# A change to a kernel

A Trainium2 kernel in raw Bass. Each change is traced through the code before it is run; then its result is given, and at the end why.

## The kernel

This version passes the check below. Parts that the changes do not touch are left out, as marked.

~~~python
from contextlib import ExitStack
import numpy as np
import concourse.bass as bass
from concourse import mybir
F32 = mybir.dt.float32
BF16 = mybir.dt.bfloat16
U32 = mybir.dt.uint32
ACT = mybir.ActivationFunctionType
ALU = mybir.AluOpType
AX = mybir.AxisListType.X
ds = bass.ds
P = 128
B, S, D = 2, 512, 256
N = B * S
NT = N // P
ST = S // P
KT = D // P
LN_EPS, HEAD_EPS = 1e-5, 1e-6
H, KV, HD = 16, 4, 128
# ... lines 20 to 23 left out
BCOLS = (BH + 2 * BKV) * BD
SPLITS = 8
E, TOPK, F, CAP, SF = 64, 4, 64, 32, 512
SLOTS = E * CAP
# ... lines 28 to 41 stand in the diff
        def sem(name):
            return ctx.enter_context(nc.semaphore(name))
        ps = ctx.enter_context(nc.psum_tensor("ps", [P, 8, 512], F32))
        wide = ps[:, 4:7, :].rearrange("p a b -> p (a b)")
        x = sb("x_res", [P, NT, D])
        xn = sb("xn", [P, NT, D])
        xnT = sb("xnT", [P, KT, N])
        ident = sb("ident", [P, P])
        identb = sb("identb", [P, P], BF16)
# ... lines 51 to 84 left out
        probs = sb("probs", [P, WIDE], F32, in_a)
        oA = sb("oA", [P, ST, HD], F32, in_a)
        in_a.close()
        low = ExitStack()
        lg = sb("lg", [P, NT, E], F32, low)
        lb = sb("lb", [P, NT, E], F32, low)
        ex = sb("ex", [P, NT, E], F32, low)
        hot = sb("hot", [P, TOPK, NT, E], F32, low)
        prod = sb("prod", [P, TOPK, NT, E], F32, low)
        chosen = sb("chosen", [P, NT, E], BF16, low)
        top = sb("top", [P, NT, 8], F32, low)
        topi = sb("topi", [P, NT, 8], U32, low)
        rmax = sb("rmax", [P, NT], F32, low)
        rz = sb("rz", [P, 2, NT], F32, low)
        expert = sb("expert", [P, TOPK, NT], F32, low)
# ... lines 100 to 116 stand in the diff
        bqs = sb("b_qs", [P, 2, BH, SPLITS, BD], BF16, low)
        bks = sb("b_ks", [P, 2, BKV, SPLITS, BD], BF16, low)
        bqT = sb("b_qT", [P, BH, S], BF16, low)
        bkT = sb("b_kT", [P, BKV, S], BF16, low)
        bv = sb("b_v", [P, ST, BKV, 32], F32, low)
        bvc = sb("b_vc", [P, ST, 32], F32, low)
# ... lines 123 to 131 left out
        boT = xn[:].rearrange("p n d -> p (n d)").rearrange("p (k s) -> p k s", s=S)
        sb("low_area", [P, LOW])
        wd = sb("w_down", [P, E // 2, D])
        wsg = sb("w_sgate", [P, KT, SF])
        wsu = sb("w_sup", [P, KT, SF])
        wsd = sb("w_sdown", [P, FT, D])
# ... lines 138 to 143 stand in the diff
        wgu = sb("w_gateup", [P, KT, E, 2 * F])
        wb = sb("w_bqkv", [P, KT, BCOLS])
        wob = sb("w_bo", [P, BKV, D])
# ... lines 147 to 153 stand in the diff
        ld_wq = [sem(f"ld_wq{i}") for i in range(2)]
        ld_wo = sem("ld_wo")
        half_ready = sem("half_ready")
        ln_stats = sem("ln_stats")
# ... lines 158 to 160 left out
        xn_ready = sem("xn_ready")
# ... lines 162 to 183 left out
        max_done = sem("max_done")
# ... lines 185 to 191 left out
        oT_done = sem("oT_done")
        wo_mm = sem("wo_mm")
        x_added = sem("x_added")
        stored = sem("stored")
# ... lines 196 to 203 stand in the diff
        ex_done = sem("ex_done")
        chosen_done = sem("chosen_done")
        pos_mm = sem("pos_mm")
        slots_ready = sem("slots_ready")
        sh_mm = sem("sh_mm")
        sh_act = sem("sh_act")
        sh_up = sem("sh_up")
# ... lines 211 to 218 stand in the diff
        gact_done = sem("gact_done")
        hg_done = sem("hg_done")
        hg_turned = sem("hg_turned")
        hgT_done = sem("hgT_done")
        dn_mm = sem("dn_mm")
        yg_done = sem("yg_done")
        y_out = [sem(f"y_out{i}") for i in range(2)]
        rows_in = [sem(f"rows_in{i}") for i in range(2)]
        mixed = sem("mixed")
        ld_b = sem("ld_b")
        ld_bw = sem("ld_bw")
# ... lines 230 to 252 left out
        TILES, HEADS = 2 * KV * ST, 2 * KV * REP
# ... lines 254 to 263 left out
        def small_steps(eng, b, body):
            for u in range(6):
                body(b * BH + u, u)
            with eng.Fori(0, BKV - 2) as i:
                for c in range(4):
                    body(i * 4 + (b * BH + 6 + c), 6 + c, i)
# ... lines 270 to 275 stand in the diff
        def key_head(r, i):
            return r // 4 if i is None else i + r // 4
        def group_of(r, i):
# ... lines 279 to 281 left out
        def _(sp):
            sp.dma_start(x[:, 0:ST, :], t["x"][0].rearrange("(n p) d -> p n d", p=P)).then_inc(ld_x[0], 16)
            sp.dma_start(x[:, ST:NT, :], t["x"][1].rearrange("(n p) d -> p n d", p=P)).then_inc(ld_x[1], 16)
            sp.dma_start(ident[:], t["ident"]).then_inc(ld_const, 16)
            sp.dma_start(cosf[:], t["cosf"]).then_inc(ld_const, 16)
            sp.dma_start(sinf[:], t["sinf"]).then_inc(ld_const, 16)
            sp.dma_start(nvec[:], t["nvec"]).then_inc(ld_const, 16)
            sp.dma_start(identb[:], t["identb"]).then_inc(ld_const, 16)
            sp.dma_start(maskb[:], t["maskb"]).then_inc(ld_const, 16)
            for g in range(KV):
                if g >= 2:
                    sp.wait_ge(gate_mm, 8 * (g - 1))
# ... lines 294 to 328 stand in the diff
        def _(pool):
            pool.memset(half[:], -0.5).then_inc(half_ready, 1)
            pool.wait_ge(half_ready, 1)
# ... lines 332 to 335 left out
            def step(s, r, i=None):
                if r < TILES:
# ... lines 338 to 340 left out
                    pool.tensor_tensor(hnm[:], hneg[:], hrs[:], ALU.mult).then_inc(head_rs, 1)
# ... lines 342 to 345 left out
                    pool.tensor_tensor(ma[:, 0:REP], nq[:, 0:REP], rotA[:, 0, n:n + 1].broadcast_to([P, REP, HD]),
                                       ALU.mult).then_inc(rotA_done, 1)
                    pool.tensor_tensor(ma[:, REP], nq[:, REP], rotA[:, 1, n], ALU.mult).then_inc(rotA_done, 1)
            pool.wait_ge(tab_ready, 1)
            steps(pool, step)
            def small_heads():
                layernorm(2)
                pool.memset(bv[:], 0.0).then_inc(bv_zero, 1)
                pool.wait_ge(ld_b, 3 * 16)
                for q in range(NT // 2):
                    pool.wait_ge(b_qkv, q + 1)
                    if q > 0:
                        pool.wait_ge(b_rot, q)
                    for n in range(2):
                        for c, (at, w) in enumerate(((0, QW), (QW, KW))):
                            heads = lambda v: v.rearrange("p (h d) -> p h d", d=BD)
                            tile = (q % 2) * 2 + n
                            pool.tensor_tensor(heads(bt1[:, 2 * at + n * w:2 * at + (n + 1) * w]), heads(bqkv[:, tile, at:at + w]),
                                               bcos[:, tile, c:c + 1].broadcast_to([P, w // BD, BD]), ALU.mult).then_inc(b_cosp, 1)
            def experts(l):
                def hidden(c):
                    pool.wait_ge(sh_act, l * 8 + c + 1)
                    pool.wait_ge(sh_up, l * 8 + c + 1)
                    at = hsh[:, c % FT, (c // FT) * S:(c // FT + 1) * S]
# ... lines 370 to 394 stand in the diff
                    for j in range(TOPK):
                        pool.indirect_dma_start(
# ... lines 397 to 408 stand in the diff
                for c in range(NT // 2):
                    act.wait_ge(xn_turned, r * NT + 2 * c + 2)
                    nc.scalar.copy(xnT[:, :, c * 2 * P:(c + 1) * 2 * P].rearrange("p k (n q) -> p n k q", n=2),
                                   ps[:, c, :].rearrange("p (n k q) -> p n k q", n=2, k=KT)).then_inc(xnT_ready, 1)
            xnT_copies(0)
            for c in range(2):
                act.wait_ge(tab_turned, c + 1)
                nc.scalar.copy(biasT[:, c], ps[:, 4 + c, :]).then_inc(tab_ready, 1)
            def step(s, r, i=None):
# ... lines 418 to 439 left out
                if r < TILES:
# ... lines 441 to 443 left out
                    nc.scalar.copy(vA[:, st, n], ps[:, 1, KC:2 * KC]).then_inc(v_done, 1)
# ... lines 445 to 449 left out
                if r >= REP and r < LAST - 1:
                    act.wait_ge(p_turned, s - REP + 1)
                    for a, b in ((0, S), (S, 2 * S), (2 * S, WIDE)):
                        nc.scalar.copy(pT[:, a:b], wide[:, a:b]).then_inc(pT_done, 1)
                if r >= REP + 1:
# ... lines 455 to 459 left out
                    nc.scalar.copy(dst.rearrange("p a b -> p (a b)"), ps[:, 7, :]).then_inc(oT_done, 1)
            steps(act, step)
            def small_heads():
                xnT_copies(2)
                act.wait_ge(bv_zero, 1)
                def step(s, r, i=None):
                    if r < BH:
                        if r >= 2:
                            act.wait_ge(b_pturned, s - 1)
                        kp = r % 2
                        banks = bank_set(r)
                        for bank, tiles in enumerate(IN_BANK):
                            act.wait_ge(b_max, s * NB + bank + 1)
                            for i4 in tiles:
                                at = SCORE_AT[i4]
                                op = nc.scalar.activation(bp[:, kp, at:at + (i4 + 1) * P], banks[:, at:at + (i4 + 1) * P],
                                                          ACT.Exp, bias=negmax[:, kp, i4:i4 + 1],
                                                          accum_out=sums[:, kp, i4:i4 + 1])
                            op.then_inc(b_exp, 1)
                    if 1 <= r <= BH:
                        act.wait_ge(b_pturned, s)
                        banks = bank_set(r - 1)
                        for a, z in ((0, S), (S, 2 * S), (2 * S, WIDE)):
                            nc.scalar.copy(bpT[:, (r - 1) % 4, a:z], banks[:, a:z]).then_inc(b_pT, 1)
                    if r >= 5 and (r - 2) % 4 == 3:
                        g = key_head(r - 5, i)
                        act.wait_ge(b_pv, g + (b * BKV + 1))
                        dst = boT[:, g] if i is None else boT[:, ds(g, 1)].rearrange("p a b -> p (a b)")
                        nc.scalar.copy(dst, ps[:, 3, :]).then_inc(b_oT, 1)
                for b in range(B):
                    for q in range(2 * b, 2 * b + 2):
                        act.wait_ge(b_qkv, q + 1)
                        n = (q % 2) * 2
                        nc.scalar.copy(bv[:, n:n + 2, :, 0:BD], bqkv[:, n:n + 2, QW + KW:]
                                       .rearrange("p n (h d) -> p n h d", d=BD)).then_inc(b_v, 1)
                    for n in range(ST):
                        act.wait_ge(b_turned, b * ST + n + 1)
                        banks = TURN_BANKS[n % 2]
                        for c in range(2):
                            nc.scalar.copy(bqT[:, 8 * c:8 * c + 8, n * P:(n + 1) * P],
                                           ps[:, banks[c], :].bitcast(BF16).rearrange("p (h q) -> p h q", q=P)).then_inc(b_qkT, 1)
                        nc.scalar.copy(bkT[:, :, n * P:(n + 1) * P],
                                       ps[:, banks[2], 0:2 * P].bitcast(BF16).rearrange("p (h q) -> p h q", q=P)).then_inc(b_qkT, 1)
                    small_steps(act, b, step)
            def experts(l):
                xnT_copies(2 * l + 1)
                act.wait_ge(shifted, l + 1)
                nc.scalar.activation(ex[:], lg[:], ACT.Exp).then_inc(ex_done, 1)
                for c in range(8):
                    act.wait_ge(sh_mm, (l * 8 + c + 1) * 2 - 1)
# ... lines 510 to 538 stand in the diff
                for n in range(NT):
                    if r == 0 and n % ST == 0:
                        dve.wait_ge(ld_x[n // ST], 16)
                    if r > 0:
                        dve.wait_ge(x_added, (r - 1) * NT + n + 1)
# ... lines 544 to 548 left out
                dve.tensor_scalar(ln_ve[:], ln_mv[:, :, 1], LN_EPS, None, ALU.add).then_inc(ln_var, 1)
                dve.wait_ge(ln_rstd, r + 1)
                for n in range(NT):
                    dve.tensor_scalar(xn[:, n], x[:, n], ln_mv[:, n, 0:1], ln_rs[:, n:n + 1], ALU.subtract,
                                      ALU.mult).then_inc(xn_ready, 1)
            layernorm(0)
            dve.wait_ge(ld_const, 6 * 16)
            dve.tensor_scalar(nvec[:, 0:2], nvec[:, 0:2], HD ** -0.5, None, ALU.mult).then_inc(tab_step, 1)
# ... lines 557 to 562 left out
            done = 1
            for c in range(2):
                w, b = nvec[:, 2 * c], nvec[:, 2 * c + 1]
                dve.tensor_tensor(halves(rotA[:, c]), halves(cosf[:]), over_tiles(w), ALU.mult).then_inc(tab_step, 1)
                dve.tensor_tensor(halves(rotB[:, c]), halves(sinf[:]), over_tiles(w, True), ALU.mult).then_inc(tab_step, 1)
# ... lines 568 to 570 left out
                dve.tensor_tensor(halves(ta), halves(cosf[:]), over_tiles(b), ALU.mult).then_inc(tab_step, 1)
                dve.tensor_tensor(halves(tb), halves(sinf[:]), over_tiles(b, True), ALU.mult).then_inc(tab_step, 1)
                done += 4
                dve.wait_ge(tab_step, done)
                dve.tensor_tensor(ta, ta, tb, ALU.add).then_inc(tab_step, 1)
                done += 1
            def step(s, r, i=None):
                if 1 <= r <= TILES:
# ... lines 579 to 583 left out
                    dve.tensor_tensor(qT[:, st, :, n * P:(n + 1) * P], ps[:, 3, :].rearrange("p (h q) -> p h q", h=REP),
                                      biasT[:, 0:1, n * P:(n + 1) * P].broadcast_to([P, REP, P]), ALU.add).then_inc(qkT_done, 1)
                    dve.tensor_tensor(kT[:, st, n * P:(n + 1) * P], ps[:, 2, 0:P], biasT[:, 1, n * P:(n + 1) * P],
                                      ALU.add).then_inc(qkT_done, 1)
# ... lines 588 to 646 left out
            def small_heads():
# ... lines 648 to 677 left out
                for b in range(B):
# ... lines 679 to 685 left out
                    for q in range(2 * b, 2 * b + 2):
# ... lines 687 to 689 left out
                        for n in range(2):
                            for c, (at, w) in enumerate(((0, QW), (QW, KW))):
                                heads = lambda v: v.rearrange("p (h u d) -> p h u d", u=2, d=BD // 2)
                                tile = (q % 2) * 2 + n
                                dve.tensor_tensor(heads(bt2[:, 2 * at + n * w:2 * at + (n + 1) * w]),
                                                  heads(bqkv[:, tile, at:at + w])[:, :, ::-1],
                                                  bsin[:, tile, c:c + 1].rearrange("p o (u d) -> p o u d", u=2)
                                                  .broadcast_to([P, w // BD, 2, BD // 2]), ALU.mult).then_inc(b_sinp, 1)
# ... lines 698 to 701 left out
                        dve.tensor_tensor(brot, bt1, bt2, ALU.add).then_inc(b_rot, 1)
# ... lines 703 to 714 left out
                        for part, v in enumerate((bp1, bp2, bp3)):
# ... lines 716 to 720 left out
                            dve.tensor_copy(bqs[:].rearrange("p n h c d -> p (n h) c d")[:, :, 3 * part:3 * part + w],
                                            qv.broadcast_to([P, 2 * BH, w, BD])).then_inc(b_stack, 1)
                            dve.tensor_copy(bks[:].rearrange("p n h c d -> p (n h) c d")[:, :, part::3],
                                            kv.broadcast_to([P, 2 * BKV, w, BD])).then_inc(b_stack, 1)
                    small_steps(dve, b, step)
                    for n in range(ST):
                        dve.wait_ge(b_wo, b * ST + n + 1)
                        at = b * ST + n
                        dve.tensor_tensor(x[:, at], x[:, at], ps[:, n % 2, 0:D], ALU.add).then_inc(x_added, 1)
            def experts(l):
                layernorm(2 * l + 1)
                done = l * ROUTE
                def link(op):
                    nonlocal done
                    done += 1
                    op.then_inc(route, 1)
                def linked():
                    dve.wait_ge(route, done)
                over_e = lambda a: a.unsqueeze(2).broadcast_to([P, NT, E])
                bank = ps[:, 4, :].rearrange("p (n e) -> p n e", e=E)
# ... lines 741 to 747 stand in the diff
                for n in range(NT):
                    link(dve.max(top[:, n], lb[:, n]))
                linked()
                for n in range(NT):
                    link(dve.max_index(topi[:, n], top[:, n], lb[:, n]))
# ... lines 753 to 759 left out
                linked()
                dve.tensor_tensor(chosen[:], prod[:, 0], prod[:, 1], ALU.add).then_inc(chosen_done, 1)
                dve.wait_ge(ex_done, l + 1)
                link(dve.tensor_reduce(rz[:, 0], ex[:], AX, ALU.add))
                linked()
# ... lines 765 to 821 stand in the diff
                        if j > 0:
                            dve.wait_ge(mixed, (l * NT + n) * (TOPK - 1) + j)
# ... lines 824 to 835 stand in the diff
                if r == 0:
                    pe.wait_ge(ld_const, 6 * 16)
                for n in range(NT):
                    pe.wait_ge(xn_ready, r * NT + n + 1)
                    for k in range(KT):
# ... lines 841 to 861 left out
            def step(s, r, i=None):
                J = REP + 1
                if 1 <= r <= TILES:
# ... lines 865 to 870 left out
                    pe.transpose(ps[:, 2, 0:P], mb[:, REP], ident[:]).then_inc(qk_turned, 1)
# ... lines 872 to 937 left out
            def small_heads():
# ... lines 939 to 978 left out
                for b in range(B):
                    if b > 0:
                        pe.wait_ge(x_added, 2 * NT + ST * b)
# ... lines 982 to 1003 left out
                    for n in range(ST):
                        if n >= 2:
                            pe.wait_ge(x_added, 2 * NT + b * ST + n - 1)
                        for g in range(BKV):
                            mm = pe.matmul(ps[:, n % 2, 0:D], boT[:, g, n * P:(n + 1) * P], wob[:, g],
                                           start=(g == 0), stop=(g == BKV - 1))
                        mm.then_inc(b_wo, 1)
            def experts(l):
# ... lines 1012 to 1025 stand in the diff
                            mm = pe.matmul(ps[:, 5, d * E:], ones[:], chosen[:, 0:NT - d].rearrange("p n e -> p (n e)"),
                                           start=False, stop=(d == NT - 1))
                        mm.then_inc(pos_mm, 1)
                    if c >= 2:
                        pe.wait_ge(sh_up, l * 8 + c - 1)
                    for bank, w in ((c % 2, wsg), (2 + c % 2, wsu)):
                        for k in range(KT):
# ... lines 1033 to 1087 stand in the diff
    ang = np.outer(np.arange(S, dtype=f), inv).astype(f)
    c, s = np.cos(ang).astype(f), np.sin(ang).astype(f)
    by_tile = lambda a: np.ascontiguousarray(a.reshape(ST, P, -1).transpose(1, 0, 2))
    bf = mybir.dt.np(BF16)
    mask = np.where(np.arange(P)[None, :] > np.arange(P)[:, None], f(-3e38), f(0))
    row = np.arange(P)
    inv = f(1) / (f(1e6) ** (np.arange(BD // 2, dtype=f) / f(BD // 2)))
    ang = np.outer(np.arange(S, dtype=f), inv).astype(f)
    bc, bs = np.cos(ang).astype(f), np.sin(ang).astype(f)
    for_both = lambda a: np.stack([by_tile(a * f(BD ** -0.5)), by_tile(a)], 2)
    return {
# ... lines 1099 to 1104 stand in the diff
        "ident": np.eye(P, dtype=f),
        "identb": np.eye(P).astype(bf),
        "maskb": mask.astype(bf),
        "cosf": by_tile(np.concatenate([c, c], 1)),
        "sinf": by_tile(np.concatenate([-s, s], 1)),
# ... lines 1110 to 1151 left out
~~~

## The check

Each version is built for the chip and then run in the instruction-level simulator with its race detector on. The run must end, and the outputs must be finite and agree with the reference within bounds. A version can fail by a data race, a semaphore race, a deadlock, NaN or inf, wrong values, a read of memory that it has not written, or a refusal by the build. The simulator fills memory that was never written with NaN and refuses most reads of bytes that still belong to an earlier tile.

## Change 1, to the kernel above

~~~diff
--- before.py
+++ after.py
@@ -28,14 +28,15 @@
 EG = P // CAP
 GROUPS = E // EG
 LOW = 16300
-ROUTE = 38
+ROUTE = 46
 FT = SF // P
+FAR = 4096.0
 SCORE_AT = [2 * S - P, 2 * S, S, 0]
 TURNED_AT = [0, S, 2 * S, 2 * S - P]
 WIDE = 2 * S + 2 * P
 IN_BANK = [[3], [2, 0], [1]]
 NB = len(IN_BANK)
-def program(nc, t, out, upto=4):
+def program(nc, t, out):
     with ExitStack() as ctx:
         def sb(name, shape, dt=F32, stack=ctx):
             return stack.enter_context(nc.sbuf_tensor(name, shape, dt))
@@ -100,17 +101,24 @@
         place = sb("place", [P, TOPK, NT], F32, low)
         score = sb("score", [P, TOPK, NT], F32, low)
         share = sb("share", [P, TOPK, NT], F32, low)
-        slot = sb("slot", [P, 3, TOPK, NT], F32, low)
-        slot_to = sb("slot_to", [P, TOPK, NT], U32, low)
+        slot = sb("slot", [P, TOPK, NT], F32, low)
+        kept = sb("kept", [P, TOPK, NT], F32, low)
+        count = lb
+        found_row = sb("found_row", [P, GROUPS], F32, low)
+        token_of = sb("token_of", [P, GROUPS], U32, low)
         slot_of = sb("slot_of", [P, TOPK, NT], U32, low)
         hsh = sb("hsh", [P, FT, N], F32, low)
         xg = sb("xg", [P, GROUPS, D], F32, low)
-        xgT = sb("xgT", [P, 2, KT, P], F32, low)
+        turn = sb("turn", [P, E * CAP // 2], F32, low)
+        xgT = turn[:, 0:2 * D].rearrange("p (a k s) -> p a k s", a=2, k=KT)
+        yg = turn[:, 2 * D:4 * D].rearrange("p (a d) -> p a d", a=2)
+        mark = [v.bitcast(BF16).rearrange("p (e c) -> p e c", c=CAP) for v in (
+            prod[:, 0:2].rearrange("p a n e -> p (a n e)"), prod[:, 2:4].rearrange("p a n e -> p (a n e)"),
+            turn[:])]
         gact = sb("gact", [P, 2, F], F32, low)
         hg = sb("hg", [P, 2, 2, F], F32, low)
         hgT = sb("hgT", [P, 2, P], F32, low)
-        yg = sb("yg", [P, 2, D], F32, low)
-        gath = hsh[:, 0:2].rearrange("p a (j d) -> p a j d", j=TOPK)
+        gath = xg[:, 0:2 * TOPK].rearrange("p (a j) d -> p a j d", j=TOPK)
         hup = xg[:].rearrange("p g d -> p (g d)").rearrange("p (c s) -> p c s", s=S)
         low.close()
         low = ExitStack()
@@ -138,6 +146,9 @@
         wr = sb("w_router", [P, KT, E])
         rbias = sb("rbias", [P, E])
         iota = sb("iota", [P, E])
+        near = sb("near", [P, CAP])
+        nought = sb("nought", [P, 2 * GROUPS], BF16)
+        number = sb("number", [P, NT, 2], BF16)
         parity = sb("parity", [P, 2])
         tri = sb("tri", [P, P], BF16)
         ones = sb("ones", [P, P], BF16)
@@ -147,7 +158,7 @@
         bb = sb("b_bias", [P, BCOLS], BF16)
         bcos = sb("b_cos", [P, ST, 2, BD])
         bsin = sb("b_sin", [P, ST, 2, BD])
-        xg_dram = nc.dram_tensor("xg_rows", [SLOTS, D], F32).ap()
+        xn_dram = nc.dram_tensor("xn_rows", [N, D], F32).ap()
         y_dram = nc.dram_tensor("y_rows", [SLOTS, D], F32).ap()
         ld_x = [sem(f"ld_x{i}") for i in range(2)]
         ld_const = sem("ld_const")
@@ -196,8 +207,12 @@
         ld_sh = sem("ld_sh")
         ld_gu = sem("ld_gu")
         ld_dn = sem("ld_dn")
-        zero_ready = sem("zero_ready")
-        xg_zeroed = sem("xg_zeroed")
+        xn_out = sem("xn_out")
+        counted = sem("counted")
+        marked = sem("marked")
+        row_found = sem("row_found")
+        mark_used = sem("mark_used")
+        tokens_ready = sem("tokens_ready")
         r_mm = sem("r_mm")
         route = sem("route")
         shifted = sem("shifted")
@@ -211,8 +226,7 @@
         sh_h = sem("sh_h")
         sd_mm = sem("sd_mm")
         sd_add = sem("sd_add")
-        rows_out = sem("rows_out")
-        xg_in = sem("xg_in")
+        xg_in = [sem(f"xg_in{g}") for g in range(GROUPS)]
         xg_turned = sem("xg_turned")
         xgT_done = sem("xgT_done")
         gu_mm = sem("gu_mm")
@@ -270,6 +284,7 @@
             for u in range(BH - 2, BH + 2):
                 body(b * BH + u, u)
         TURN_BANKS = ((2, 3, 7), (6, 0, 1))
+        MARKED_BY = (0, 0, 0, 1, 2, 4, 6, 8)
         def bank_set(u):
             first = 4 * (u % 2)
             return ps[:, first:first + NB, :].rearrange("p a b -> p (a b)")
@@ -294,35 +309,27 @@
                 sp.dma_start(wq[:, g % 2], t["w_qkvg"][g]).then_inc(ld_wq[g % 2], 16)
                 if g == 1:
                     sp.dma_start(wo[:], t["w_o"]).then_inc(ld_wo, 16)
-            if upto >= 2:
-                sp.wait_ge(oT_done, HEADS)
-                for tile, name in ((wsg, "w_sgate"), (wsu, "w_sup"), (wsd, "w_sdown"), (wr, "w_router"),
-                                   (rbias, "rbias"), (iota, "iota"), (parity, "parity"), (tri, "tri"), (ones, "ones")):
-                    sp.dma_start(tile[:], t[name]).then_inc(ld_sh, 16)
-                sp.dma_start(wgu[:], t["w_gateup"]).then_inc(ld_gu, 16)
-                sp.wait_ge(wo_mm, NT)
-                sp.dma_start(wd[:], t["w_down"]).then_inc(ld_dn, 16)
-                sp.wait_ge(zero_ready, 1)
-                sp.dma_start(xg_dram.rearrange("(g p) d -> p g d", p=P), xg[:]).then_inc(xg_zeroed, 16)
-            if upto >= 3:
-                for tile, name in ((bb, "b_bias"), (bcos, "b_cos"), (bsin, "b_sin")):
-                    sp.dma_start(tile[:], t[name]).then_inc(ld_b, 16)
-            def small_heads():
-                pass
+            sp.wait_ge(oT_done, HEADS)
+            for tile, name in ((wsg, "w_sgate"), (wsu, "w_sup"), (wsd, "w_sdown"), (wr, "w_router"),
+                               (rbias, "rbias"), (iota, "iota"), (near, "near"), (number, "number"), (nought, "nought"), (parity, "parity"), (tri, "tri"), (ones, "ones")):
+                sp.dma_start(tile[:], t[name]).then_inc(ld_sh, 16)
+            sp.dma_start(wgu[:], t["w_gateup"]).then_inc(ld_gu, 16)
+            sp.wait_ge(wo_mm, NT)
+            sp.dma_start(wd[:], t["w_down"]).then_inc(ld_dn, 16)
+            for tile, name in ((bb, "b_bias"), (bcos, "b_cos"), (bsin, "b_sin")):
+                sp.dma_start(tile[:], t[name]).then_inc(ld_b, 16)
             def experts(l):
-                sp.wait_ge(rows_out, (l + 1) * TOPK * NT * 16)
-                sp.wait_ge(sh_h, (l + 1) * 8)
-                sp.dma_start(xg[:], xg_dram.rearrange("(g p) d -> p g d", p=P)).then_inc(xg_in, 16)
+                sp.wait_ge(xn_ready, (2 * l + 2) * NT)
+                if l > 0:
+                    for g in range(GROUPS):
+                        sp.wait_ge(xg_in[g], l * 16)
+                sp.dma_start(xn_dram.rearrange("(n p) d -> p n d", p=P), xn[:]).then_inc(xn_out, 16)
                 for g in range(GROUPS):
                     sp.wait_ge(yg_done, l * GROUPS + g + 1)
                     sp.dma_start(y_dram[g * P:(g + 1) * P, :], yg[:, g % 2]).then_inc(y_out[g % 2], 16)
-            if upto >= 2:
-                experts(0)
-            if upto >= 3:
-                small_heads()
-            if upto >= 4:
-                experts(1)
-            sp.wait_ge(x_added, NT * upto)
+            experts(0)
+            experts(1)
+            sp.wait_ge(x_added, NT * 4)
             sp.dma_start(out.rearrange("b (n p) d -> p (b n) d", p=P), x[:]).then_inc(stored, 16)
             sp.wait_ge(stored, 16)
         @block.gpsimd
@@ -370,25 +377,22 @@
                     pool.tensor_tensor(at, at, hup[:, c], ALU.mult).then_inc(sh_h, 1)
                 if l == 0:
                     pool.wait_ge(wo_mm, NT)
-                    pool.memset(xg[:], 0.0).then_inc(zero_ready, 1)
-                if l == 0 and upto >= 3:
                     pool.dma_start(wb[:], t["w_bqkv"]).then_inc(ld_bw, 16)
                     pool.dma_start(wob[:], t["w_bo"]).then_inc(ld_bw, 16)
                 layernorm(2 * l + 1)
-                for c in range(4):
+                for c in range(8):
                     hidden(c)
-                pool.wait_ge(slots_ready, 2 * l + 1)
-                pool.wait_ge(xg_zeroed, 16)
-                for n in range(NT):
-                    for j in range(TOPK):
-                        pool.indirect_dma_start(
-                            out=xg_dram, out_offset=bass.IndirectOffsetOnAxis(ap=slot_to[:, j, n:n + 1], axis=0),
-                            in_=xn[:, n], in_offset=None, bounds_check=SLOTS - 1, oob_is_err=False).then_inc(rows_out, 16)
-                for c in range(4, 8):
-                    hidden(c)
+                pool.wait_ge(tokens_ready, l + 1)
+                pool.wait_ge(xn_out, (l + 1) * 16)
+                pool.wait_ge(sh_h, (l + 1) * 8)
+                for g in range(GROUPS):
+                    pool.indirect_dma_start(
+                        out=xg[:, g], out_offset=None, in_=xn_dram,
+                        in_offset=bass.IndirectOffsetOnAxis(ap=token_of[:, g:g + 1], axis=0),
+                        bounds_check=N - 1, oob_is_err=False).then_inc(xg_in[g], 16)
                 for i in range(2):
                     pool.wait_ge(y_out[i], (l + 1) * GROUPS // 2 * 16)
-                pool.wait_ge(slots_ready, 2 * l + 2)
+                pool.wait_ge(slots_ready, l + 1)
                 for n in range(NT):
                     if n >= 2 or l > 0:
                         pool.wait_ge(x_added, 2 * l * NT + NT + n - 1)
@@ -397,12 +401,9 @@
                             out=gath[:, n % 2, j], out_offset=None, in_=y_dram,
                             in_offset=bass.IndirectOffsetOnAxis(ap=slot_of[:, j, n:n + 1], axis=0),
                             bounds_check=SLOTS - 1, oob_is_err=False).then_inc(rows_in[n % 2], 16)
-            if upto >= 2:
-                experts(0)
-            if upto >= 3:
-                small_heads()
-            if upto >= 4:
-                experts(1)
+            experts(0)
+            small_heads()
+            experts(1)
         @block.scalar
         def _(act):
             def xnT_copies(r):
@@ -510,29 +511,28 @@
                     nc.scalar.activation(hsh[:, c % FT, (c // FT) * S:(c // FT + 1) * S], ps[:, c % 2, :],
                                          ACT.Silu).then_inc(sh_act, 1)
                     act.wait_ge(sh_mm, (l * 8 + c + 1) * 2)
-                    if l == 0 and c == 0:
-                        act.wait_ge(xg_zeroed, 16)
+                    if l > 0 and c == 0:
+                        act.wait_ge(x_added, (2 * l + 1) * NT)
                     nc.scalar.copy(hup[:, c], ps[:, 2 + c % 2, :]).then_inc(sh_up, 1)
-                for g in range(GROUPS + 1):
-                    if g < GROUPS:
-                        u = l * GROUPS + g
+                for it in range(GROUPS + 2):
+                    if it < GROUPS:
+                        g, u = it, l * GROUPS + it
                         act.wait_ge(xg_turned, u + 1)
                         nc.scalar.copy(xgT[:, g % 2].rearrange("p k s -> p (k s)"),
                                        ps[:, g % 2, 0:KT * P]).then_inc(xgT_done, 1)
+                    if 1 <= it <= GROUPS:
+                        g, u = it - 1, l * GROUPS + it - 1
                         act.wait_ge(gu_mm, u + 1)
                         if g >= 2:
                             act.wait_ge(hg_done, 2 * u - 2)
                         nc.scalar.activation(gact[:, g % 2], ps[:, 2 + g % 2, 0:F], ACT.Silu).then_inc(gact_done, 1)
-                    if g >= 1:
-                        u = l * GROUPS + g - 1
+                    if it >= 2:
+                        g, u = it - 2, l * GROUPS + it - 2
                         act.wait_ge(hg_turned, u + 1)
-                        nc.scalar.copy(hgT[:, (g - 1) % 2], ps[:, 4 + (g - 1) % 2, 0:P]).then_inc(hgT_done, 1)
-            if upto >= 2:
-                experts(0)
-            if upto >= 3:
-                small_heads()
-            if upto >= 4:
-                experts(1)
+                        nc.scalar.copy(hgT[:, g % 2], ps[:, 4, 0:P]).then_inc(hgT_done, 1)
+            experts(0)
+            small_heads()
+            experts(1)
         @block.vector
         def _(dve):
             def layernorm(r):
@@ -741,7 +741,7 @@
                 dve.wait_ge(r_mm, l + 1)
                 link(dve.tensor_reduce(rmax[:], bank, AX, ALU.max))
                 if l == 0:
-                    dve.wait_ge(ld_sh, 9 * 16)
+                    dve.wait_ge(ld_sh, 12 * 16)
                 link(dve.tensor_tensor(lb[:], bank, rbias[:].unsqueeze(1).broadcast_to([P, NT, E]), ALU.add))
                 linked()
                 dve.tensor_tensor(lg[:], bank, over_e(rmax[:]), ALU.subtract).then_inc(shifted, 1)
@@ -765,57 +765,66 @@
                 link(dve.reciprocal(rz[:, 1], rz[:, 0]))
                 linked()
                 link(dve.tensor_tensor(ex[:], ex[:], over_e(rz[:, 1]), ALU.mult))
-                linked()
                 dve.wait_ge(chosen_done, l + 1)
-                link(dve.tensor_tensor(prod[:], hot[:], ex[:].unsqueeze(1).broadcast_to([P, TOPK, NT, E]), ALU.mult))
-                linked()
-                link(dve.tensor_reduce(score[:], prod[:], AX, ALU.add))
-                linked()
-                link(dve.tensor_reduce(rz[:, 0], score[:].rearrange("p j n -> p n j"), AX, ALU.add))
-                linked()
-                link(dve.reciprocal(rz[:, 1], rz[:, 0]))
-                linked()
-                link(dve.tensor_tensor(share[:], score[:], rz[:, 1].unsqueeze(1).broadcast_to([P, TOPK, NT]), ALU.mult))
                 dve.wait_ge(pos_mm, l + 1)
-                link(dve.tensor_tensor(prod[:], hot[:], ps[:, 5, :].rearrange("p (n e) -> p n e", e=E).unsqueeze(1)
-                                       .broadcast_to([P, TOPK, NT, E]), ALU.mult))
-                linked()
-                link(dve.tensor_reduce(place[:], prod[:], AX, ALU.add))
-                linked()
-                link(dve.tensor_scalar(slot[:, 0], place[:], float(CAP), float(4 * SLOTS), ALU.is_ge, ALU.mult))
-                link(dve.tensor_scalar(slot[:, 1], place[:], float(CAP - 1), None, ALU.min))
-                link(dve.tensor_scalar(slot[:, 2], place[:], float(CAP), None, ALU.is_lt))
-                linked()
-                link(dve.tensor_tensor(slot[:, 0], slot[:, 0], place[:], ALU.add))
-                link(dve.tensor_tensor(share[:], share[:], slot[:, 2], ALU.mult))
-                linked()
-                link(dve.scalar_tensor_tensor(out=slot[:, 0], in0=expert[:], scalar=float(CAP), in1=slot[:, 0],
-                                              op0=ALU.mult, op1=ALU.add))
-                link(dve.scalar_tensor_tensor(out=slot[:, 1], in0=expert[:], scalar=float(CAP), in1=slot[:, 1],
-                                              op0=ALU.mult, op1=ALU.add))
-                linked()
-                dve.tensor_copy(slot_to[:], slot[:, 0]).then_inc(slots_ready, 1)
-                dve.tensor_copy(slot_of[:], slot[:, 1]).then_inc(slots_ready, 1)
-                assert done == (l + 1) * ROUTE, done
+                ahead = ps[:, 5, :].rearrange("p (n e) -> p n e", e=E)
+                dve.scalar_tensor_tensor(out=count[:], in0=chosen[:], scalar=-FAR, in1=ahead, op0=ALU.mult,
+                                         op1=ALU.add).then_inc(counted, 1)
+                dve.wait_ge(counted, l + 1)
                 for n in range(NT):
-                    dve.wait_ge(sd_mm, l * NT + n + 1)
-                    dve.tensor_tensor(x[:, n], x[:, n], ps[:, 6 + n % 2, 0:D], ALU.add).then_inc(sd_add, 1)
-                for g in range(GROUPS + 1):
-                    if g < GROUPS:
-                        u = l * GROUPS + g
+                    if n >= 3:
+                        dve.wait_ge(mark_used, l * NT + n - 2)
+                    dve.tensor_tensor(mark[n % 3], count[:, n].unsqueeze(2).broadcast_to([P, E, CAP]),
+                                      near[:].unsqueeze(1).broadcast_to([P, E, CAP]), ALU.is_equal).then_inc(marked, 1)
+                dve.wait_ge(mark_used, (l + 1) * NT)
+                found = ps[:, 4, 0:2 * GROUPS].rearrange("p (g c) -> p g c", c=2)
+                dve.tensor_copy(found_row[:], found[:, :, 1]).then_inc(row_found, 1)
+                dve.wait_ge(row_found, l + 1)
+                dve.scalar_tensor_tensor(out=token_of[:], in0=found[:, :, 0], scalar=float(P), in1=found_row[:],
+                                         op0=ALU.mult, op1=ALU.add).then_inc(tokens_ready, 1)
+                for it in range(1, GROUPS + 3):
+                    if it <= GROUPS:
+                        g, u = it - 1, l * GROUPS + it - 1
                         dve.wait_ge(gact_done, u + 1)
                         if g >= 2:
                             dve.wait_ge(hg_turned, u - 1)
                         for c in range(2):
                             dve.scalar_tensor_tensor(out=hg[:, g % 2, c], in0=gact[:, g % 2], scalar=parity[:, c:c + 1],
                                                      in1=ps[:, 2 + g % 2, F:2 * F], op0=ALU.mult, op1=ALU.mult).then_inc(hg_done, 1)
-                    if g >= 1:
-                        q = g - 1
-                        dve.wait_ge(dn_mm, l * GROUPS + q + 1)
-                        if q >= 2 or l > 0:
-                            dve.wait_ge(y_out[q % 2], (l * GROUPS // 2 + q // 2) * 16)
-                        dve.tensor_copy(yg[:, q % 2], ps[:, 6 + q % 2, 0:D]).then_inc(yg_done, 1)
+                    if it >= 3:
+                        g, u = it - 3, l * GROUPS + it - 3
+                        dve.wait_ge(dn_mm, u + 1)
+                        if g >= 2 or l > 0:
+                            dve.wait_ge(y_out[g % 2], (u // 2) * 16)
+                        dve.tensor_copy(yg[:, g % 2], ps[:, 6 + g % 2, 0:D]).then_inc(yg_done, 1)
+                    j, piece = (it - 1) // 4, (it - 1) % 4
+                    if it <= 4 * TOPK:
+                        linked()
+                        if piece == 0:
+                            link(dve.tensor_tensor(prod[:, j], hot[:, j], ex[:], ALU.mult))
+                        elif piece == 1:
+                            link(dve.tensor_reduce(score[:, j], prod[:, j], AX, ALU.add))
+                        elif piece == 2:
+                            link(dve.tensor_tensor(prod[:, j], hot[:, j], ahead, ALU.mult))
+                        else:
+                            link(dve.tensor_reduce(place[:, j], prod[:, j], AX, ALU.add))
+                    elif it == 4 * TOPK + 1:
+                        linked()
+                        link(dve.tensor_scalar(slot[:], place[:], float(CAP - 1), None, ALU.min))
+                        link(dve.tensor_scalar(kept[:], place[:], float(CAP), None, ALU.is_lt))
+                        link(dve.tensor_reduce(rz[:, 0], score[:].rearrange("p j n -> p n j"), AX, ALU.add))
+                        linked()
+                        dve.scalar_tensor_tensor(out=slot_of[:], in0=expert[:], scalar=float(CAP), in1=slot[:],
+                                                 op0=ALU.mult, op1=ALU.add).then_inc(slots_ready, 1)
+                        link(dve.reciprocal(rz[:, 1], rz[:, 0]))
+                        link(dve.tensor_tensor(score[:], score[:], kept[:], ALU.mult))
+                        linked()
+                        link(dve.tensor_tensor(share[:], score[:], rz[:, 1].unsqueeze(1).broadcast_to([P, TOPK, NT]), ALU.mult))
+                linked()
+                assert done == (l + 1) * ROUTE, done
                 for n in range(NT):
+                    dve.wait_ge(sd_mm, l * NT + n + 1)
+                    dve.tensor_tensor(x[:, n], x[:, n], ps[:, n % 2, 0:D], ALU.add).then_inc(sd_add, 1)
                     dve.wait_ge(rows_in[n % 2], (l * NT // 2 + n // 2 + 1) * TOPK * 16)
                     dve.wait_ge(sd_add, l * NT + n + 1)
                     for j in range(TOPK):
@@ -824,12 +833,9 @@
                         dve.scalar_tensor_tensor(out=x[:, n], in0=gath[:, n % 2, j], scalar=share[:, j, n:n + 1],
                                                  in1=x[:, n], op0=ALU.mult, op1=ALU.add) \
                             .then_inc(mixed if j < TOPK - 1 else x_added, 1)
-            if upto >= 2:
-                experts(0)
-            if upto >= 3:
-                small_heads()
-            if upto >= 4:
-                experts(1)
+            experts(0)
+            small_heads()
+            experts(1)
         @block.tensor
         def _(pe):
             def turn_xn(r):
@@ -1012,14 +1018,15 @@
                 turn_xn(2 * l + 1)
                 pe.wait_ge(xnT_ready, (2 * l + 2) * NT // 2)
                 if l == 0:
-                    pe.wait_ge(ld_sh, 9 * 16)
+                    pe.wait_ge(ld_sh, 12 * 16)
                 for n in range(NT):
                     for k in range(KT):
                         mm = pe.matmul(ps[:, 4, n * E:(n + 1) * E], xnT[:, k, n * P:(n + 1) * P], wr[:, k],
                                        start=(k == 0), stop=(k == KT - 1))
                 mm.then_inc(r_mm, 1)
+                tile = 0
                 for c in range(8):
-                    if c == 5:
+                    if c == 3:
                         pe.wait_ge(chosen_done, l + 1)
                         pe.matmul(ps[:, 5, :], tri[:], chosen[:].rearrange("p n e -> p (n e)"), start=True, stop=False)
                         for d in range(1, NT):
@@ -1033,55 +1040,63 @@
                             mm = pe.matmul(ps[:, bank, :], w[:, k, (c % FT) * P:(c % FT + 1) * P],
                                            xnT[:, k, (c // FT) * S:(c // FT + 1) * S], start=(k == 0), stop=(k == KT - 1))
                         mm.then_inc(sh_mm, 1)
+                    while tile < MARKED_BY[c]:
+                        pe.wait_ge(marked, l * NT + tile + 1)
+                        if tile == 0:
+                            pe.matmul(ps[:, 4, 0:2 * GROUPS], identb[:], nought[:], start=True, stop=False)
+                        for g in range(GROUPS):
+                            mm = pe.matmul(ps[:, 4, 2 * g:2 * g + 2], mark[tile % 3][:, g * EG:(g + 1) * EG, :].rearrange("p e c -> p (e c)"),
+                                           number[:, tile], start=False, stop=(tile == NT - 1 and g == GROUPS - 1))
+                        mm.then_inc(mark_used, 1)
+                        tile += 1
+                if l == 0:
+                    pe.wait_ge(ld_gu, 16)
+                    pe.wait_ge(ld_dn, 16)
+                pe.wait_ge(sh_up, (l + 1) * 8)
+                pe.wait_ge(tokens_ready, l + 1)
+                for it in range(GROUPS + 3):
+                    if it < GROUPS:
+                        g = it
+                        pe.wait_ge(xg_in[g], (l + 1) * 16)
+                        for k in range(KT):
+                            mm = pe.transpose(ps[:, g % 2, k * P:(k + 1) * P], xg[:, g, k * P:(k + 1) * P], ident[:])
+                        mm.then_inc(xg_turned, 1)
+                    if 1 <= it <= GROUPS:
+                        g, u = it - 1, l * GROUPS + it - 1
+                        pe.wait_ge(xgT_done, u + 1)
+                        if g >= 2:
+                            pe.wait_ge(hg_done, 2 * u - 2)
+                        for k in range(KT):
+                            for e in range(EG):
+                                mm = pe.matmul(ps[e * CAP:(e + 1) * CAP, 2 + g % 2, 0:2 * F], xgT[:, g % 2, k, e * CAP:(e + 1) * CAP],
+                                               wgu[:, k, g * EG + e], start=(k == 0), stop=(k == KT - 1))
+                        mm.then_inc(gu_mm, 1)
+                    if 2 <= it <= GROUPS + 1:
+                        g, u = it - 2, l * GROUPS + it - 2
+                        pe.wait_ge(hg_done, 2 * u + 2)
+                        if g >= 1:
+                            pe.wait_ge(hgT_done, u)
+                        pe.transpose(ps[:, 4, 0:P], hg[:, g % 2].rearrange("p c f -> p (c f)"), ident[:]).then_inc(hg_turned, 1)
+                    if it >= 3:
+                        g, u = it - 3, l * GROUPS + it - 3
+                        pe.wait_ge(hgT_done, u + 1)
+                        if g >= 2:
+                            pe.wait_ge(yg_done, u - 1)
+                        for e in range(EG):
+                            mm = pe.matmul(ps[e * CAP:(e + 1) * CAP, 6 + g % 2, 0:D], hgT[:, g % 2, e * CAP:(e + 1) * CAP],
+                                           wd[:, (g * EG + e) // 2], start=True, stop=True)
+                        mm.then_inc(dn_mm, 1)
+                pe.wait_ge(sh_h, (l + 1) * 8)
                 for n in range(NT):
-                    pe.wait_ge(sh_h, l * 8 + (n // ST + 1) * FT)
                     if n >= 2:
                         pe.wait_ge(sd_add, l * NT + n - 1)
                     for f in range(FT):
-                        mm = pe.matmul(ps[:, 6 + n % 2, 0:D], hsh[:, f, n * P:(n + 1) * P], wsd[:, f],
+                        mm = pe.matmul(ps[:, n % 2, 0:D], hsh[:, f, n * P:(n + 1) * P], wsd[:, f],
                                        start=(f == 0), stop=(f == FT - 1))
                     mm.then_inc(sd_mm, 1)
-                if l == 0:
-                    pe.wait_ge(ld_gu, 16)
-                    pe.wait_ge(ld_dn, 16)
-                pe.wait_ge(xg_in, (l + 1) * 16)
-                pe.wait_ge(sh_up, (l + 1) * 8)
-                pe.wait_ge(sd_add, (l + 1) * NT)
-                for g in range(GROUPS + 2):
-                    if g < GROUPS:
-                        u = l * GROUPS + g
-                        for k in range(KT):
-                            mm = pe.transpose(ps[:, g % 2, k * P:(k + 1) * P], xg[:, g, k * P:(k + 1) * P], ident[:])
-                        mm.then_inc(xg_turned, 1)
-                    if 1 <= g <= GROUPS:
-                        q = g - 1
-                        u = l * GROUPS + q
-                        pe.wait_ge(xgT_done, u + 1)
-                        if q >= 2:
-                            pe.wait_ge(hg_done, 2 * u - 2)
-                        for k in range(KT):
-                            for e in range(EG):
-                                mm = pe.matmul(ps[e * CAP:(e + 1) * CAP, 2 + q % 2, 0:2 * F], xgT[:, q % 2, k, e * CAP:(e + 1) * CAP],
-                                               wgu[:, k, q * EG + e], start=(k == 0), stop=(k == KT - 1))
-                        mm.then_inc(gu_mm, 1)
-                    if g >= 2:
-                        q = g - 2
-                        u = l * GROUPS + q
-                        pe.wait_ge(hg_done, 2 * u + 2)
-                        pe.transpose(ps[:, 4 + q % 2, 0:P], hg[:, q % 2].rearrange("p c f -> p (c f)"), ident[:]).then_inc(hg_turned, 1)
-                        pe.wait_ge(hgT_done, u + 1)
-                        if q >= 2:
-                            pe.wait_ge(yg_done, u - 1)
-                        for e in range(EG):
-                            mm = pe.matmul(ps[e * CAP:(e + 1) * CAP, 6 + q % 2, 0:D], hgT[:, q % 2, e * CAP:(e + 1) * CAP],
-                                           wd[:, (q * EG + e) // 2], start=True, stop=True)
-                        mm.then_inc(dn_mm, 1)
-            if upto >= 2:
-                experts(0)
-            if upto >= 3:
-                small_heads()
-            if upto >= 4:
-                experts(1)
+            experts(0)
+            small_heads()
+            experts(1)
 def constants():
     f = np.float32
     inv = f(1) / (f(1e6) ** (np.arange(0, HD, 2, dtype=f) / f(HD)))
@@ -1099,6 +1114,9 @@
         "b_cos": for_both(np.concatenate([bc, bc], 1)),
         "b_sin": for_both(np.concatenate([-bs, bs], 1)),
         "iota": np.tile(np.arange(E, dtype=f), (P, 1)),
+        "nought": np.zeros((P, 2 * GROUPS)).astype(bf),
+        "near": np.tile(np.arange(CAP, dtype=f) - f(FAR), (P, 1)),
+        "number": np.stack([np.tile(np.arange(NT), (P, 1)), np.tile(row[:, None], (1, NT))], 2).astype(f).astype(bf),
         "parity": np.stack([row // CAP % 2 == 0, row // CAP % 2 == 1], 1).astype(f),
         "tri": (row[:, None] < row[None, :]).astype(bf),
         "ones": np.ones((P, P)).astype(bf),
~~~

### Trace

1. The hunks, in order.
 - Constants: `ROUTE` 38 to 46, `FAR` = 4096, `upto` removed.
 - Low buffers: `slot`, `kept`, `found_row`, `token_of`, `turn`. `count` is `lb`; `xgT` and `yg` lie in `turn`; `mark` lies in `prod` and `turn`; `gath` moves from `hsh` to `xg`.
 - New tables `near`, `nought`, `number`; DRAM `xn_dram`; six semaphores added, `xg_in` split into 16, four removed or replaced.
 - SP: twelve `ld_sh` loads, `xn` stored to DRAM.
 - Pool: scatter replaced by 16 gathers, memset removed.
 - ACT, DVE, PE: three-deep expert pipeline. `found` is in bank 4, `ahead` in bank 5, the hidden transpose in bank 4, and the shared down product moves to banks 0 and 1.

2. Space. EG = 4, GROUPS = 16. Low area, bytes per partition: `lg`, `lb`, `ex` 6144; `hot` and `prod` 16384; `chosen` 1024; `top`, `topi` 512; `rmax`, `rz` 96; `expert`, `place`, `score`, `share` 512; `slot`, `kept`, `found_row`, `token_of`, `slot_of` 512; `hsh` 16384; `xg` 16384; `turn` 4096; `gact`, `hg`, `hgT` 2560. The sum is 64608, under 4*16300 = 65200; the earlier sum was 64736. Outside it, growth is 128 + 64 + 32 = 224 bytes. The grand total is fairly full (the visible large tensors and tables come near 207 KiB if the head dimension is 16) and includes left-out lines, so it cannot be formed. This stays a small risk.

3. Alias sizes. `prod[:, 0:2]` is 2*512 fp32, or 2048 bf16, equal to E*CAP. `turn` is 1024 fp32, again 2048 bf16. `xgT` takes 512 fp32 and `yg` the other 512. `gath` takes `xg[:, 0:8]`, split 2 by 4. All fit.

4. Does `ROUTE` hold? The old code removed 5 links (prod, score, rz, reciprocal, share), 2 for place, 3 for slot, 2 and 2: 14. So 24 remain. The new loop adds 16, then `slot`, `kept`, `rz`, reciprocal, score and share: 6. 24 + 22 = 46. The assert is met.

5. Marks. `count` = -4096*chosen + ahead; `near` = c - 4096. A chosen entry at place 5 gives -4091 and equals c = 5; an unchosen one is nonnegative and never matches; place 40 matches no c below 32. All are exact in fp32. Matmul of `mark` (tokens by 128 slots) with `number` (tile, row) yields both numbers per slot, at most 127, exact in bf16. An empty slot gives token 0, a valid row. `token_of` = 128*tile + row; in0 is PSUM and in1 is SBUF `found_row`, so only one PSUM tensor input.

6. Written bits in bank 4. The `nought` matmul with `start=True` clears the bank and writes zeros to columns 0:32 on all 128 partitions, then every group uses `start=False` and adds. The Trainium skill's PSUM page says exactly this: add where the bit is set. No second `start` enters bank 4 before `tokens_ready`. The router's bank 4 readers on DVE precede `shifted` and `lb`, which precede `chosen_done` and `marked`. Closed.

7. Mark slots. n = 0, 1, 2 write freely; n = 3 waits `mark_used` >= 1, n = 7 waits 5, which is tile 4 used (slot 1). `count` waits `pos_mm` and `chosen_done`, and `counted` is waited before the marks. The prior reads of `prod` end with `chosen_done`. `prod[:, j]` is rewritten only after `mark_used` reaches (l+1)*8. The `linked()` removed after the `ex` multiply reappears at it = 1 before `ex` is read.

8. Does PE deadlock? At c = 3 it waits `chosen_done`, emits `pos_mm`, then wants one mark; c = 4 wants tile 2, c = 5 four, c = 7 eight. DVE needs only `ex_done`, `pos_mm` and `mark_used`, all ahead of it. ACT's copies do not wait on DVE marks. Pool's `hidden` follows `sh_act` and `sh_up`. No cycle.

9. Gather. SP stores `xn` after `xn_ready` 8(2l+2): 16 for l = 0, 32 for l = 1, matching layernorms 1 and 3. Pool waits `xn_out`, `tokens_ready` and all eight `sh_h`, so the `hup` bytes under `xg` are finished. Each gather has its own `xg_in[g]`, as the DMA page wants. For l = 1 SP waits every `xg_in` at 16 before overwriting `xn_dram`. Later rewriting of `xn` by layernorm 2 follows `x_added`, which follows `rows_in`, which pool issued after `xn_out`.

10. Expert pipeline, first trips. it = 0: PE turns g = 0 into bank 0, ACT copies. it = 1: PE waits `xgT_done` 1, writes bank 2; ACT then DVE read it. it = 2: transpose into bank 4 after `hg_done` 2; for g = 1 it waits `hgT_done` 1. it = 3: down product into bank 6, DVE copies after `dn_mm` 1. Middle, g = 7: gate-up waits `hg_done` 12, which means g = 5 finished, same bank 3; `yg[1]` waits `y_out[1]` >= 48, the three DMAs of g = 1, 3, 5. Last: g = 15 is turned at it = 15, down at it = 18, and the ranges 18, 1..18 and 19 cover each stage. The xgT slot for g is free because ACT waited `gu_mm` for g-2 in the trip before. The hgT slot for g relies on `dn_mm` of g-2 preceding the transpose on PE; the TensorE page states matmuls complete in program order.

11. `turn` reuse. ACT writes `xgT` only after `xg_turned`, which PE issues after `tokens_ready`, after all mark reads. In layer 1 `mark[2]` overwrites `yg`, whose DMAs were awaited by pool before the layer 0 gathers. Closed.

12. Route pieces. it = 1..16 handle j = 0..3, four pieces each, reading `ahead` in bank 5, which PE does not write then. At it = 17 `slot`, `kept` and `rz` are linked before use; `score` is masked only after the reduction that sums it; `share` follows a link. A dropped token gets slot 31 of its expert and share 0, with a finite row.

13. Tail. Banks 0 and 1 are free after `xgT_done` for all groups. PE n = 2 waits `sd_add` 1; DVE reaches that at n = 0. `gath` overwrites `xg` after all `y_out`, hence after every transpose. n = 2 waits `x_added` 9 in layer 0 and 25 in layer 1. ACT's first `hup` of layer 1 waits `x_added` 24, after the layer 0 `gath` reads. The removed `xg_zeroed` wait in layer 0 ordered `hup` after `wo_mm`; `sh_mm` comes from PE after those matmuls.

14. Counts and loads. The list holds 12 transfers, and both waits are 12*16. `ld_b` still totals 48. `near` holds integers exactly in fp32. The final `x_added` is 32. The uint32 output of `scalar_tensor_tensor` takes exact integers; the Trainium skill does not say that this is refused.

15. Weighing: no certain fault stands. The riskiest access is the `mark[2]`/`xgT`/`yg` overlay in `turn`, closed by `dve.wait_ge(mark_used, (l + 1) * NT)` and PE's wait on `tokens_ready`. The residual doubts are the unformable SBUF total and left-out lines. The forecast is a pass.

Verdict before the run: it passes the check (chance of passing: 80 in 100).

### Result

The version passed the check.

## Why change 1 passed

A near version failed with a data race:

~~~text
RaceCondition: Single-core race (core 0)
WRITE(w_bqkv) without proper synchronization with prior op WRITE(probs) which is Activation instruction #445, but this WRITE is only synchronized with Activation instructions through #443. The current op is SDMA packets on SWDGE queue 0 (qPoolDynamic) engines 0,1,2,3,4,5,6,7,8,9,10,11,12,13,14,15 (#0 on engine 0).
Prior Instruction I-1298 : ACT Activation wait:S[max_done]>=83 out=[dt.float32@probs_set+512:[[1280, 128], [1, 384]], dt.float32@sums_set+6:[[8, 128], [1, 1]]] in=[dt.float32@ps_set+2560:[[4096, 128], [1, 384]], dt.float32@negmax_set+6:[[8, 128], [1, 1]], 1, 0] func=ActivationFunctionType.Exp 
[cut]
~~~

From that version to this one (the hunks that bear on the fault; 15 others are left out):

~~~diff
--- before.py
+++ after.py
@@ -384,5 +376,6 @@
                     at = hsh[:, c % FT, (c // FT) * S:(c // FT + 1) * S]
                     pool.tensor_tensor(at, at, hup[:, c], ALU.mult).then_inc(sh_h, 1)
-                if l == 0 and upto >= 3:
+                if l == 0:
+                    pool.wait_ge(wo_mm, NT)
                     pool.dma_start(wb[:], t["w_bqkv"]).then_inc(ld_bw, 16)
                     pool.dma_start(wob[:], t["w_bo"]).then_inc(ld_bw, 16)
~~~

The easily broken place is Pool's prefetch of `wb`. `probs` lives on the `in_a` stack, which is closed before the later weights are allocated, and the message shows that `w_bqkv` shares bytes with it. `pool.dma_start(wb[:], t["w_bqkv"])` must therefore start after attention has finished with `probs`.

The passing version keeps `pool.wait_ge(wo_mm, NT)` directly in front of that load, although change 1 removes the `xg` memset that stood between them. The near version had `if l == 0 and upto >= 3:` and then the load, with no `wo_mm` wait. Its message names that pair: WRITE(w_bqkv) on the Pool queue against WRITE(probs) by Activation #445, an Exp, with the load ordered only after Activation #443.

`wo_mm` at NT marks the last output projections. That these follow every Exp goes through oT copies whose producing lines are partly left out; the pass supports it. In the kernel before the change the same wait gave the order.

The rule comes from the message: a DMA that overwrites reused bytes last accessed by another engine's compute needs a wait covering the last access to them. The DMA skill page agrees on where it goes: a semaphore wait happens on the issuing sequencer before dispatch.

On a chip. No chip run of this version is shown, and a pass in the simulator leaves that open.

The trace in hindsight. No single step decided the forecast; steps 4 to 13 closed the new routing, gathers and pipeline. The real risk was not examined: step 1 lists "memset removed" for Pool but does not say that `pool.wait_ge(wo_mm, NT)` stays, and no step asks what lies under `wb`. Step 13 uses `wo_mm` only for `hup`. Step 15 names the `turn` overlay as riskiest, and the near run failed elsewhere. Step 2 left the space total open and step 14 the uint32 output; the result settles both for the build and simulator. Step 7's claim about earlier `prod` reads and step 2's total rest partly on left-out lines.

To carry over. When a change removes an instruction that sat between a semaphore wait and a DMA into reused SBUF, check that the wait survives and covers the last access by the buffer that held those bytes before.
